# A change to a kernel

A Trainium2 kernel in raw Bass. Each change is traced through the code before it is run; then its result is given, and at the end why.

## The inputs

The reference program's inputs, by name, type and shape:

~~~text
x: float32 [3125, 256]
src: int32 [53125]
dst: int32 [53125]
edge_type_200: int32 [53125]
edge_weight: float32 [53125]
L0_gnn_Ws: float32 [4, 256, 64]
L0_gnn_bs: float32 [4, 64]
L0_gnn_aw: float32 [4, 129]
L0_gnn_ab: float32 [4]
L0_ffn_gate_w: float32 [256, 16]
L0_ffn_gate_b: float32 [16]
L0_ffn_w1: float32 [16, 256, 512]
L0_ffn_w2: float32 [16, 256, 512]
L0_ffn_w3: float32 [16, 512, 256]
L1_gnn_rel_emb: float32 [200, 256]
L1_gnn_weight_neighbor: float32 [256, 256]
L1_gnn_a: float32 [768, 1]
L1_gnn_W3: float32 [768, 768]
L1_gnn_loop_weight: float32 [256, 256]
L1_gnn_evolve_loop_weight: float32 [256, 256]
L1_ffn_attention_mask: float32 [8, 1, 1, 256]
L1_ffn_wr: float32 [256, 1]
L1_ffn_br: float32 [1]
L1_ffn_w1: float32 [256, 1024]
L1_ffn_b1: float32 [1024]
L1_ffn_w2: float32 [1024, 256]
L1_ffn_b2: float32 [256]
~~~

## The kernel

This version passes the check below. Parts that the changes do not touch are left out, as marked.

~~~python
from contextlib import ExitStack
import numpy as np
import concourse.bass as bass
from concourse import mybir
F32 = mybir.dt.float32
I32 = mybir.dt.int32
BF16 = mybir.dt.bfloat16
ALU = mybir.AluOpType
ACT = mybir.ActivationFunctionType
AX = mybir.AxisListType
P = 128
DEPTH = 4
TPG = 4
TPUS = (1, 1)
class Chain:
    def __init__(self, eng, sem):
        self.eng, self.sem, self.n, self.i, self.per = eng, sem, 0, None, 0
# ... lines 18 to 24 left out
        self.i, self.per, self.at, self.start = i, per, self.n, start
# ... lines 26 to 28 left out
def build(nc, a, out):
# ... lines 30 to 39 left out
    KD = D // P
    MT = (2 * N + NE * (P - 1)) // P
# ... lines 42 to 58 left out
    def sb(name, shape, dt=F32, c=ctx):
        return c.enter_context(nc.sbuf_tensor(name, shape, dt))
    def ps(name, shape, c):
        return c.enter_context(nc.psum_tensor(name, shape, F32))
    phase_sems = []
    def sem(name):
        phase_sems.append(nc.alloc_semaphore(name=name))
        return phase_sems[-1]
# ... lines 67 to 70 left out
    X = sb("X", [P, NT, D])
# ... lines 72 to 77 left out
    ident_b = sb("ident_b", [P, P], BF16)
# ... lines 79 to 82 left out
    before = sb("before", [P, P])
# ... lines 84 to 89 left out
    def hold(eng, name):
        eng.sem_inc(turn[name], 1)
    def ring(G, depth):
        def pipeline(eng, ahead, behind, step, besides=()):
            for s in range(-ahead, depth):
                step(s, None)
            at = 1
            for turns, beside in besides:
                with eng.Fori(at, at + turns) as q:
                    for r in range(depth):
                        step(None, (q, r))
                        beside(q, r)
                at += turns
            if at < G // depth - 1:
                with eng.Fori(at, G // depth - 1) as q:
                    for r in range(depth):
                        step(None, (q, r))
            for s in range((G // depth - 1) * depth, G + behind):
                step(s, None)
        def locate(s, dyn, shift):
            if dyn is None:
                g = s + shift
                return None if g < 0 or g >= G else (g, g // depth, g % depth)
            q, r = dyn
            return q * depth + (r + shift), q + (r + shift) // depth, (r + shift) % depth
        def back(eng, s, g, n, per=1, extra=0):
            if not isinstance(g, int) or g - n >= 0:
                eng.wait_ge(s, (g - n + 1) * per + extra)
# ... lines 118 to 137 left out
    class Dense:
# ... lines 139 to 171 left out
        def scalar_std(self, act, i, t0, n):
# ... lines 173 to 175 left out
            nc.scalar.activation(var, var, ACT.Sqrt, bias=eps[:, :], scale=1.0 / D).then_inc(self.std, 1)
# ... lines 177 to 186 left out
        def scaled(self, act, at):
# ... lines 188 to 191 left out
            nc.scalar.activation(self.xn[:, r, :], X[:, bass.ds(t, 1), :].rearrange("p a d -> p (a d)"), ACT.Identity,
                                 bias=norm_of[:, 1, bass.ds(t, 1)], scale=norm_of[:, 3, bass.ds(t, 1)])\
# ... lines 194 to 217 left out
        def run_pe(self, pe, weight):
            def step(s, dyn):
                nxt, now = (self.locate(s, dyn, d) for d in (1, 0))
                if nxt is not None:
                    self.transposes(pe, nxt)
                if now is not None:
                    self.products(pe, now, weight)
# ... lines 225 to 228 left out
        def run_dve(self, dve, use):
            def step(s, dyn):
                soon, now = (self.locate(s, dyn, d) for d in (2, 0))
                if soon is not None:
                    self.norm(dve, soon)
                if now is not None:
                    dve.wait_ge(self.product, now[0] + 1)
                    use(now)
# ... lines 237 to 293 left out
    CB = 25
# ... lines 295 to 302 left out
    TILES = 4 * P
    CHUNKS = TILES * P // CK
    assert E == EP * EC and EC % CB == 0 and N < PIECE and ROWS <= P and NBLK * NB <= 512
    UNITS = [(E + NT * (u * P - 1)) // (u * P) for u in TPUS]
    GROUPS = [-(-n * u // TPG) for n, u in zip(UNITS, TPUS)]
# ... lines 308 to 310 left out
    KINDS = (1, 2)
# ... lines 312 to 317 left out
    unumber = sb("unumber", [P, 4])
# ... lines 319 to 325 left out
    seg_d = [dram(f"edge_rows{l}", (TILES, KINDS[l] * P), BF16) for l in range(2)]
# ... lines 327 to 335 left out
    class EdgeSort:
# ... lines 337 to 458 left out
        def chunks(self, link, work):
# ... lines 460 to 464 left out
            delta, step = by_block(flat[7]), by_block(flat[5])
# ... lines 466 to 555 left out
        def row_hots(self, act, k, rows):
# ... lines 557 to 559 left out
            for c in range(ACT_HOTS):
                ins = nc.scalar.activation(at[:, c, :], iota[0:EP, 0:ROWS], ACT.Abs, scale=-1.0,
                                           bias=self.posf[:, k * CB + c:k * CB + c + 1])
            ins.then_inc(self.spaced, 1)
            act.wait_ge(self.spaced, k - FIRST_HOT + 1)
            nc.scalar.activation(at, at, ACT.Relu, scale=-1.0, bias=ones[0:EP, 0:1]).then_inc(self.row_hot, 1)
# ... lines 566 to 689 left out
    with ExitStack() as c:
# ... lines 691 to 732 left out
        with nc.Block() as block:
            @block.sync
            def _(sp):
# ... lines 736 to 744 left out
                sp.dma_start(awb[:, :, :].rearrange("p h o -> p (h o)"),
                             a["L0_gnn_aw"].rearrange("h o -> (h o)").partition_broadcast(P)).then_inc(wloaded, 16)
                sp.dma_start(biasrow[:, 0:D],
                             a["L0_gnn_bs"].rearrange("h o -> (h o)").partition_broadcast(P)).then_inc(wloaded, 16)
# ... lines 749 to 757 left out
                def store(s, dyn):
                    t, q, r = dn.locate(s, dyn, 0)
                    sp.wait_ge(fready, t + 1)
                    sp.dma_start(table0[bass.ds(t * P, P), :], frow[:, r, :]).then_inc(fstored[r], 16)
# ... lines 762 to 766 left out
            def _(pool):
# ... lines 768 to 791 left out
                g.tensor_copy(ident_b[:, :], ident[:, :]).then_inc(consts, 1)
# ... lines 793 to 802 left out
            def _(dve):
# ... lines 804 to 851 left out
                def features(at):
# ... lines 853 to 857 left out
                    v.tensor_tensor(own_f[0][:, 0, bass.ds(t, 1), :].rearrange("p a h -> p (a h)"),
# ... lines 859 to 895 left out
    end_phase()
    def edge_phase(l, c, table, width, accw, acc, heads, post):
        tag = f"e{l}_"
        tpu = TPUS[l]
        units = TPG // tpu
        rows = sb(tag + "rows", [P, DEPTH, TPG, width + (R // 2 if l else 0)], c=c)
# ... lines 902 to 912 stand in the diff
        names = ("oh_ready", "ohT_ready", "ohR_ready", "off_ready", "own_e", "own_used", "score", "weight", "payload",
                 "summed", "added", "gidx_ready", "counted", "table_done", "acc_zero", "weight_kept")
        S = {n: sem(tag + n) for n in names}
        terms = heads * 3
        seen = sb(tag + "own_of_unit", [P, terms, UNITS_L[l]], BF16, c=c)
        ownT = sb(tag + "own_turned", [NT, terms, P], BF16, c=c)
        at_tile = sb(tag + "at_tile", [NT, UNITS_L[l]], BF16, c=c)
# ... lines 920 to 926 stand in the diff
            @block.sync
            def _(sp):
                if post.get("sync"):
# ... lines 930 to 947 stand in the diff
                def step(s, dyn):
                    at = locate(s, dyn, 0)
                    if at is None:
                        return
                    g, q, r = at
                    back(pool, S["summed"], g, DEPTH)
                    pool.wait_ge(S["gidx_ready"], g + 1)
                    hold(pool, "pool")
                    for t in range(TPG):
                        pool.indirect_dma_start(
                            out=rows[:, r, t, 0:width], out_offset=None, in_=table,
                            in_offset=bass.IndirectOffsetOnAxis(ap=gidx[:, r, t:t + 1], axis=0))\
                            .then_inc(fetched[r], 16)
                pipeline(pool, 0, 0, step)
            @block.vector
            def _(dve):
# ... lines 964 to 966 left out
                v.tensor_scalar(at_tile[:, :], unit_tile[l][0:NT, 0:UNITS_L[l]], unumber[0:NT, 0:1], None, ALU.is_equal)\
# ... lines 968 to 973 left out
                for k in range(terms):
                    dve.wait_ge(own_spread, k + 1)
                    v.tensor_copy(seen[:, k, :], psO[:, 3 if k % 2 else k // 2 % 3, 0:UNITS_L[l]])\
                        .then_inc(own_kept, 1)
                dve.wait_ge(S["acc_zero"], 2)
                if post.get("bulk"):
# ... lines 980 to 995 stand in the diff
                        hold(dve, "dve")
                def tiles_of(at):
                    g, q, r = at
                    hold(dve, "dve")
                    return nc.values_load_multi_w_load_instructions(
                        unit_tile[l][0:1, bass.ds(g * units, units)], engines=[mybir.EngineType.DVE], min_val=0,
                        max_val=NT - 1, skip_runtime_bounds_check_because="starts counted up to a unit, less one")[1]
                def add(at, tiles, j):
# ... lines 1004 to 1008 left out
                    d = acc[:, bass.ds(tiles[j], 1), :].rearrange("p a w -> p (a w)")
                    v.tensor_tensor(d, d, psO[:, units * (r % (4 // units)) + j, 0:accw], ALU.add).then_inc(S["added"], 1)
                def step(s, dyn):
                    nxt, now, last = (locate(s, dyn, d) for d in (2, 0, -2))
                    if last is not None:
                        tiles = tiles_of(last)
                    for j, score in enumerate(post["score"]):
                        if now is not None:
                            score(dve, v, now, rows, psA, sc, S, fetched)
                        if last is not None and j < units:
                            add(last, tiles, j)
                    if now is not None:
                        for payload in post["payload"]:
                            payload(dve, v, now, rows, psA, sc, oh, S)
                    if nxt is not None:
                        onehots(nxt)
                    if s == GROUPS[l] and post.get("dve_after"):
                        post["dve_after"](dve)
                pipeline(dve, 2, 2, step, post.get("dve_besides", ()))
            @block.scalar
            def _(act):
                def indices(at):
                    g, q, r = at
                    if not isinstance(g, int) or g >= DEPTH:
                        act.wait_ge(fetched[r], q * (16 * TPG))
                        hold(act, "act")
                    nc.scalar.activation(gidx[:, r, :], other[l][:, bass.ds(g * TPG, TPG)], ACT.Copy)\
# ... lines 1036 to 1044 stand in the diff
                    nc.scalar.activation(ohT[:, r % 2, :, :], off_row[:, :, :], ACT.Relu, scale=-1.0, bias=ones[:, 0:1])\
                        .then_inc(S["ohT_ready"], 1)
                def step(s, dyn):
                    soon, nxt, now = (locate(s, dyn, d) for d in (3, 2, 0))
                    if now is not None:
                        post["exp"](act, now, rows, psA, sc, S)
                    if soon is not None:
                        indices(soon)
                    if nxt is not None:
                        if l:
                            turned_hots(nxt)
                        post["counts"](act, nxt, rows, oh, S)
                pipeline(act, 3, 0, step, post.get("act_besides", ()))
            @block.tensor
            def _(pe):
                per = min(4, terms)
                for k in range(terms):
                    ins = pe.matmul(psO[0:NT, k // per, k % per * P:(k % per + 1) * P],
                                    own[l][:, :, :, :].rearrange("p t h j -> p t (h j)")[:, :, k], ident_b[:, :],
                                    start=True, stop=True)
                    if k % per == per - 1:
                        ins.then_inc(own_turned, 1)
                pe.wait_ge(tile_marked, 1)
                pe.wait_ge(own_placed, terms // per)
                for k in range(terms):
                    if k >= 2:
                        pe.wait_ge(own_kept, k - 1)
# ... lines 1072 to 1079 stand in the diff
                        if l:
                            pe.wait_ge(S["ohR_ready"], g + 1)
                        back(pe, S["own_used"], g, 2)
                        if post.get("spread"):
                            back(pe, S["payload"], g, 2)
                        hold(pe, "pe")
                        for t in range(TPG):
                            out = psA[:, r % 2, t * 3 * heads:(t + 1) * 3 * heads]
                            ins = pe.matmul(out, ohT[:, r % 2, t, :], seen[:, :, bass.ds(g * units + t // tpu, 1)]
                                            .rearrange("p k a -> p (k a)"), start=True, stop=(l == 0))
                            if l:
                                pe.matmul(out, ohR[:, r % 2, 0, t, :], relcol[:, 0, :], start=False, stop=False)
# ... lines 1092 to 1097 stand in the diff
                        if post.get("spread"):
                            pe.wait_ge(S["weight_kept"], g + 1)
                        pe.wait_ge(S["counted" if l else "oh_ready"], g + 1)
                        for t in range(TPG):
                            u = t // tpu
                            if t % tpu == 0:
                                back(pe, S["added"], g, 4 // units, per=units, extra=u + 1 - units)
# ... lines 1105 to 1111 stand in the diff
        with ExitStack() as c:
            edge_term = sb("edge_term", [P, ST[0], H], c=c)
            awe = sb("awe", [P, H, 2 * O + 1], c=c)
            abb = sb("abb", [P, H], c=c)
            s_score, own_summed = sem("l0_score_steps"), sem("l0_own_summed")
            def l0_sync(sp, S):
                sp.dma_start(awe[:, :, :].rearrange("p h o -> p (h o)"),
                             a["L0_gnn_aw"].rearrange("h o -> (h o)").partition_broadcast(P)).then_inc(S["table_done"], 16)
                sp.dma_start(abb[:, :], a["L0_gnn_ab"].partition_broadcast(P)).then_inc(S["table_done"], 16)
# ... lines 1121 to 1131 left out
            def l0_own(dve, v, at, rows, psA, sc, S, fetched):
                g, q, r = at
                dve.wait_ge(S["own_e"], g + 1)
                v.tensor_reduce(sc[:, r % 2, :, :], psA[:, r % 2, 0:TPG * H * 3]
                                .rearrange("p (t h j) -> p t h j", t=TPG, h=H), AX.X, ALU.add).then_inc(S["own_used"], 1)
            def l0_edge(dve, v, at, rows, psA, sc, S, fetched):
                g, q, r = at
                s = sc[:, r % 2, :, :]
                dve.wait_ge(S["own_used"], g + 1)
                v.tensor_tensor(s, s, edge_term[:, bass.ds(g * TPG, TPG), :], ALU.add).then_inc(own_summed, 1)
            def l0_pair(dve, v, at, rows, psA, sc, S, fetched):
# ... lines 1143 to 1145 left out
                dve.wait_ge(fetched[r], q * (16 * TPG) + 16 * TPG)
                v.tensor_tensor(s, s, rows[:, r, :, D:D + H], ALU.add).then_inc(s_score, 1)
            def l0_clamp(dve, v, at, rows, psA, sc, S, fetched):
# ... lines 1149 to 1152 left out
            def spread(psA, r):
                return psA[:, r % 2, 3 * TPG * H:4 * TPG * H].rearrange("p (t h) -> p t h", t=TPG)
            def l0_exp(act, at, rows, psA, sc, S):
# ... lines 1156 to 1159 left out
                nc.scalar.activation(spread(psA, r), sc[:, r % 2, :, :], ACT.Exp).then_inc(S["weight"], 1)
            apart = sb("apart", [P, TPG, P], c=c)
            spaced = sem("l0_spaced")
            def l0_hot(act, at, rows, oh, S):
                g, q, r = at
                act.wait_ge(S["oh_ready"], g)
                hold(act, "act")
                for t in range(TPG):
                    ins = nc.scalar.activation(apart[:, t, :], iota[:, 0:P], ACT.Abs, scale=-1.0,
                                               bias=seg[0][:, bass.ds(g * TPG + t, 1)])
                ins.then_inc(spaced, 1)
                if not isinstance(g, int) or g >= DEPTH:
                    act.wait_ge(S["summed"], g - (DEPTH - 1))
                act.wait_ge(spaced, g + 1)
                nc.scalar.activation(oh[:, r, :, :], apart[:, :, :], ACT.Relu, scale=-1.0, bias=ones[:, 0:1])\
                    .then_inc(S["oh_ready"], 1)
            def l0_payload(dve, v, at, rows, psA, sc, oh, S):
# ... lines 1177 to 1179 left out
                v.tensor_tensor(f, f, spread(psA, r).unsqueeze(3).to_broadcast([P, TPG, H, O]), ALU.mult)\
# ... lines 1181 to 1183 left out
            HOT_TURNS, RUN_TURNS = NB // 2, NBLK // 2 + 1
            W3_TURNS = 3 * KD // 2
            assert NB % 2 == 0 and DEPTH == 4 and HOT_TURNS + RUN_TURNS + W3_TURNS <= GROUPS[0] // DEPTH - 2
            bucket_marked, block_run = sem("l1_bucket_marked"), sem("l1_block_run")
            nought = ps("nought", [P, 512], c)
            nothing = nought[0:EP, 0:1].to_broadcast([EP, NB * CB])
# ... lines 1190 to 1202 stand in the diff
                if r % 2 == 0:
                    j = (q - (HOT_TURNS + RUN_TURNS)) * 2 + r // 2
                    nc.vector.wait_ge(w3_loaded, 64)
                    hold(nc.vector, "dve")
                    row = w3r[:, bass.ds(j, 1), :].rearrange("p a n -> p (a n)")
                    nc.vector.scalar_tensor_tensor(row, row, 1.0, arow[:, :], ALU.mult, ALU.mult,
                                                   accum_out=wcol[:, bass.ds(j, 1)])
            def l1_hot(q, r):
                if r % 2 == 0:
                    b = (q - 1) * 2 + r // 2
                    hold(nc.vector, "dve")
                    nc.vector.tensor_scalar(es1.hot[:, :, bass.ds(b, 1), :].rearrange("p k a c -> p k (a c)"),
                                            keyb1[:, :].rearrange("p (k c) -> p k c", c=CB),
                                            iota[0:EP, bass.ds(b, 1)], None, ALU.is_equal).then_inc(bucket_marked, 1)
            def l1_runs(q, r):
                n = NB * CB
                if r % 2 == 0:
                    k = (q - (1 + HOT_TURNS)) * 2 + r // 2
                    nc.vector.wait_ge(bucket_marked, NB)
                    hold(nc.vector, "dve")
                    at = bass.ds(k * n, n)
                    nc.vector.tensor_tensor_scan(flat_run[0:EP, at], flat_hot[0:EP, at], nothing,
                                                 0.0, ALU.add, ALU.max).then_inc(block_run, 1)
            def l1_totals(dve):
                n = NB * CB
                at = slice((NBLK - 1) * n, NBLK * n)
                nc.vector.tensor_tensor_scan(flat_run[0:EP, at], flat_hot[0:EP, at], flat_hot[0:EP, at],
                                             0.0, ALU.add, ALU.max).then_inc(block_run, 1)
                dve.wait_ge(block_run, NBLK)
                es1.totals_of_runs()
            edge_phase(0, c, table0, A0, A0, acc0, H,
# ... lines 1234 to 1240 stand in the diff
            dn.leaving = [sem(f"ln1_stored{r}") for r in range(CH)]
            gw = sb("gw", [P, KD, NE], c=c)
            gb = sb("gb", [P, NE], c=c)
            prob = sb("prob", [P, NT, NE], c=c)
            pick = sb("pick", [P, NT, NE], c=c)
            col = sb("col", [P, 8, NT], c=c)
# ... lines 1247 to 1250 left out
            srt.unumber = sb("unumber2", [P, MT], c=c)
            zero = sb("zero", [P, 8, D], c=c)
            psE = ps("sort1_ps", [P, 3, 512], c)
# ... lines 1254 to 1275 left out
            with nc.Block() as block:
                @block.sync
                def _(sp):
                    sp.dma_start(gw[:, :, :], a["L0_ffn_gate_w"].rearrange("(j p) e -> p j e", p=P)).then_inc(gloaded, 16)
                    sp.dma_start(gb[:, :], a["L0_ffn_gate_b"].partition_broadcast(P)).then_inc(gloaded, 16)
# ... lines 1281 to 1287 left out
                    def store(s, dyn):
                        t, q, r = dn.locate(s, dyn, 0)
                        sp.wait_ge(dn.normed, t + 1)
                        sp.dma_start(token_d[bass.ds((t + 1) * P, P), :], dn.xn[:, r, :]).then_inc(dn.leaving[r], 16)
                    dn.pipeline(sp, 0, 0, store)
# ... lines 1293 to 1296 left out
                def _(pool):
                    nc.gpsimd.memset(zero[:, 0, :], 0.0).then_inc(zset, 1)
                    nc.gpsimd.iota(srt.unumber[:, :], [[1, MT]], base=0, channel_multiplier=0,
# ... lines 1300 to 1303 left out
                def _(dve):
# ... lines 1305 to 1311 left out
                    def prepare(i, j):
                        t0 = i * CH
                        at = slice(t0, t0 + CH)
# ... lines 1315 to 1400 left out
                    column, row = psE[:, 0, 0:MT], psE[:, 0, MT:2 * MT]
# ... lines 1402 to 1409 left out
                def _(act):
# ... lines 1411 to 1430 left out
                    for t in range(NT):
                        ins = nc.scalar.activation(second[:, t, :], iota_b[:, 0:P], ACT.Abs, scale=-1.0,
                                                   bias=lowf[:, t:t + 1])
                    ins.then_inc(low_spaced, 1)
                    act.wait_ge(low_spaced, 1)
                    nc.scalar.activation(second, second, ACT.Relu, scale=-1.0, bias=ones[:, 0:1]).then_inc(low_marked, 1)
# ... lines 1437 to 1460 left out
            with ExitStack() as cc:
# ... lines 1462 to 1491 left out
                xland = [sem(f"m_xland{r}") for r in range(DEPTH)]
                wland = [sem(f"m_wland{r}") for r in range(WD)]
                ystored = [sem(f"m_ystored{r}") for r in range(DEPTH)]
# ... lines 1495 to 1509 left out
                pipeline, locate, back = ring(MT, WD)
                with nc.Block() as block:
                    @block.sync
                    def _(sp):
                        def step(s, dyn):
                            t, q, r = locate(s, dyn, 0)
                            back(sp, S["h2"], t, WD)
                            hold(sp, "sp")
                            e = sp.value_load(texp[0:1, bass.ds(t, 1)], min_val=0, max_val=NE - 1)
                            for w, d in ((w1s, a["L0_ffn_w1"]), (w2s, a["L0_ffn_w2"]), (w3s, a["L0_ffn_w3"])):
                                if w is w3s:
                                    back(sp, S["y"], t, WD)
                                sp.dma_start(w[r], d[bass.ds(e, 1), :, :]
                                             .rearrange("e (j p) n -> p (e j) n", p=P)).then_inc(wland[r], 16)
# ... lines 1524 to 1527 left out
                    def _(pool):
                        for s in range(1 - DEPTH, MT + 2):
                            t = s + DEPTH - 1
                            if t < MT:
                                if t >= DEPTH:
                                    pool.wait_ge(S["turned"], t - DEPTH + 1)
                                pool.indirect_dma_start(
                                    out=xs[:, t % DEPTH, :], out_offset=None, in_=token_d,
                                    in_offset=bass.IndirectOffsetOnAxis(ap=slot_row[:, 0, t:t + 1], axis=0))\
                                    .then_inc(xland[t % DEPTH], 16)
                            if s == 0:
                                nc.gpsimd.memset(ordered1, 0.0).then_inc(cleared, 1)
                            if s >= 2:
                                t = s - 2
                                pool.wait_ge(S["y_copied"], t + 1)
                                pool.indirect_dma_start(
                                    out=chosen_d,
                                    out_offset=bass.IndirectOffsetOnAxis(ap=slot_row[:, 1, t:t + 1], axis=0),
                                    in_=ys[:, t % DEPTH, :], in_offset=None).then_inc(ystored[t % DEPTH], 16)
# ... lines 1547 to 1549 left out
                        for r in range(DEPTH):
                            pool.wait_ge(ystored[r], 16 * (MT // DEPTH))
# ... lines 1552 to 1589 left out
                    def _(act):
                        for s in range(-1, MT + 1):
# ... lines 1592 to 1604 left out
                            if s >= 1:
                                t = s - 1
                                act.wait_ge(S["y"], t + 1)
                                if t >= DEPTH:
                                    act.wait_ge(ystored[t % DEPTH], t // DEPTH * 16)
# ... lines 1610 to 1612 left out
                    def _(pe):
                        for s in range(-1, MT + 1):
                            if s + 1 < MT:
                                t = s + 1
                                pe.wait_ge(xland[t % DEPTH], t // DEPTH * 16 + 16)
# ... lines 1618 to 1652 left out
    with ExitStack() as c4:
# ... lines 1654 to 1656 left out
        with ExitStack() as c:
            wl = sb("wl", [P, KD, 2 * D], c=c)
            with ExitStack() as cc:
# ... lines 1660 to 1676 left out
                with nc.Block() as block:
                    @block.sync
                    def _(sp):
# ... lines 1680 to 1690 left out
                        def store(s, dyn):
                            t, q, r = dn.locate(s, dyn, 0)
                            sp.wait_ge(fready, t + 1)
                            sp.dma_start(table1[bass.ds(t * P, P), :], frow[:, r, :]).then_inc(fstored[r], 16)
# ... lines 1695 to 1704 left out
                    def _(dve):
# ... lines 1706 to 1725 left out
                        def mix(t, j):
                            xt, row = (m[:, t, :] for m in (X, token_rows[j]))
                            v.scalar_tensor_tensor(xt, row, wts[:, j, t:t + 1], xt, ALU.mult, ALU.add).then_inc(mixed, 1)
# ... lines 1729 to 1741 left out
                        for s in range(-LEAD, NT + 2):
                            t = s + LEAD
                            prior, last = (dn.locate(s, None, d) for d in (-2, -1))
# ... lines 1745 to 1754 left out
                            if last is not None:
                                rests(last)
# ... lines 1757 to 1771 left out
                    def _(act):
                        def step(s, dyn):
                            now, last, prior = (dn.locate(s, dyn, d) for d in (0, -1, -2))
                            if (s + 3) % CH == 0 and s + 3 < NT:
                                i = (s + 3) // CH
                                dn.scalar_std(act, i, i * CH, CH)
                            if s + 2 >= 0 and s + 2 < NT:
                                act.wait_ge(moved, (s + 2) // CH + 1)
                                dn.scaled(act, dn.locate(s, None, 2))
                            if now is not None:
                                t, q, r = now
                                if not isinstance(t, int) or t >= CH:
                                    act.wait_ge(turned_kept, t - (CH - 1))
                                    hold(act, "act")
                                dn.copy(act, now)
                            if prior is not None:
                                t, q, r = prior
                                act.wait_ge(dn.used, t + 1)
                                nc.scalar.activation(parts[:, r, 2:2 + D], rest1[:, r, :], ACT.Copy)\
                                    .then_inc(mid_ready, 1)
                            if last is not None:
                                t, q, r = last
                                act.wait_ge(dn.product, t + 1)
                                if not isinstance(t, int) or t >= CH:
                                    act.wait_ge(fstored[r], q * 16)
                                hold(act, "act")
                                nc.scalar.activation(frow[:, r, 0:1], dn.psF[:, r % 2, D:D + 1], ACT.Copy)
                                nc.scalar.activation(own_f[1][:, 0, bass.ds(t, 1), :].rearrange("p a h -> p (a h)"),
                                                     dn.psF[:, r % 2, D + 1:W1], ACT.Copy)
                                nc.scalar.activation(parts[:, r, 2 + 2 * D:T1], dn.psF[:, r % 2, 0:D], ACT.Copy)\
                                    .then_inc(high_ready, 1)
                                nc.scalar.activation(loops[:, bass.ds(t, 1), 0:D].rearrange("p a n -> p (a n)"),
                                                     dn.xT[:, r, :, :].rearrange("p j n -> p (j n)"), ACT.Copy)\
                                    .then_inc(turned_kept, 1)
                        ready_table(act, ACT.Sqrt)
                        for s in range(-3, NT + 2):
                            step(s, None)
                    @block.tensor
                    def _(pe):
# ... lines 1811 to 1822 left out
                        def step(s, dyn):
                            nxt, now = (dn.locate(s, dyn, d) for d in (1, 0))
                            if nxt is not None:
                                dn.transposes(pe, nxt)
                            if now is not None:
                                t, q, r = now
                                dn.products(pe, now, wn)
                        dn.pipeline(pe, 1, 0, step)
                end_phase()
            inverse = sb("inverse", [P, 2, TPG], c=c)
            over = sb("one_over_sum", [P, 2, TPG], c=c)
            pipeline, locate, back = ring(GROUPS[1], DEPTH)
            mine = sb("own_sum1", [P, 2, TPG], c=c)
            tail, own_summed, leaked = (sem("l1_" + n) for n in ("tail", "own_summed", "leaked"))
            away = sb("away", [P, TPG, R], BF16, c=c)
            measured = sem("l1_measured")
            def l1_counts(act, at, rows, oh, S):
# ... lines 1840 to 1842 left out
                hold(act, "act")
                for t in range(TPG):
                    ins = nc.scalar.activation(away[:, t, :], iota_b[:, :], ACT.Abs, scale=-1.0,
                                               bias=etype1[:, bass.ds(g * TPG + t, 1)])
                ins.then_inc(measured, 1)
                back(act, S["summed"], g, DEPTH)
                act.wait_ge(measured, g + 1)
                nc.scalar.activation(counts[:, :, T1:T1 + R], away[:, :, :], ACT.Relu, scale=-1.0, bias=ones[:, 0:1])\
                    .then_inc(S["counted"], 1)
            def l1_own(dve, v, at, rows, psA, sc, S, fetched):
                g, q, r = at
                dve.wait_ge(S["own_e"], g + 1)
                v.tensor_reduce(mine[:, r % 2, :], psA[:, r % 2, 0:TPG * 3].rearrange("p (t j) -> p t j", t=TPG),
                                AX.X, ALU.add).then_inc(S["own_used"], 1)
            def l1_pair(dve, v, at, rows, psA, sc, S, fetched):
                g, q, r = at
                s = sc[:, r % 2, :, :]
                dve.wait_ge(S["own_used"], g + 1)
                dve.wait_ge(fetched[r], q * (16 * TPG) + 16 * TPG)
                v.tensor_tensor(s, rows[:, r, :, 0:1], mine[:, r % 2, :].unsqueeze(2), ALU.add).then_inc(own_summed, 1)
            def l1_leak(dve, v, at, rows, psA, sc, S, fetched):
                g, q, r = at
                s = sc[:, r % 2, :, :]
                dve.wait_ge(own_summed, g + 1)
                v.scalar_tensor_tensor(s, s, 0.01, s, ALU.mult, ALU.max).then_inc(leaked, 1)
            def l1_shift(dve, v, at, rows, psA, sc, S, fetched):
# ... lines 1869 to 1872 left out
            def l1_exp(act, at, rows, psA, sc, S):
                g, q, r = at
                act.wait_ge(S["score"], g + 1)
                nc.scalar.activation(over[:, r % 2, :], sc[:, r % 2, :, 0], ACT.Exp, scale=-1.0)
                nc.scalar.activation(sc[:, r % 2, :, :], sc[:, r % 2, :, :], ACT.Exp).then_inc(S["weight"], 1)
            def l1_inverse(dve, v, at, rows, psA, sc, oh, S):
# ... lines 1879 to 1883 left out
            def l1_share(dve, v, at, rows, psA, sc, oh, S):
                g, q, r = at
                dve.wait_ge(tail, g + 1)
                hold(dve, "dve")
                for t in range(TPG):
                    ins = v.tensor_scalar(oh[:, r, t, :], iota_b[:, 0:P], seg[1][:, bass.ds(g * TPG + t, 1)],
                                          inverse[:, r % 2, t:t + 1], ALU.is_equal, ALU.mult)
                ins.then_inc(S["payload"], 1)
            psL = ps("psL", [P, 512], c)
            staged = sb("turned_tile", [P, KD, P], c=c)
            staged_ready, looped, loop_kept = sem("l1_staged"), sem("l1_looped"), sem("l1_loop_kept")
            def l1_act_beside(q, r):
                act = nc.scalar
                tile = loops[:, bass.ds(q - 1, 1), :].rearrange("p a n -> p (a n)")
                if r == 0:
                    hold(act, "act")
                    act.activation(staged[:, :, :].rearrange("p j n -> p (j n)"), tile[:, 0:D], ACT.Copy)\
                        .then_inc(staged_ready, 1)
                if r == 2:
                    act.wait_ge(looped, q)
                    hold(act, "act")
                    act.activation(tile, psL[:, :], ACT.Copy).then_inc(loop_kept, 1)
            def l1_pe_beside(q, r):
                pe = nc.tensor
                if r == 1:
# ... lines 1909 to 1912 left out
                    pe.matmul(psL[:, D:2 * D], ident[:, :], X[:, bass.ds(q - 1, 1), :].rearrange("p a d -> p (a d)"),
# ... lines 1914 to 1917 left out
            def l1_product(pe, out, oh, rows, r, t, start, stop):
                lhs, row = oh[:, r, t, :], rows[:, r, t, :].bitcast(BF16)
                pe.matmul(out[:, 0:A1], lhs, row[:, 2 + 2 * D:T1 + R], start=start, stop=False)
                pe.matmul(out[:, 0:D], lhs, row[:, 2:2 + D], start=False, stop=False)
                return pe.matmul(out[:, 0:D], lhs, row[:, 2 + D:2 + 2 * D], start=False, stop=stop)
            edge_phase(1, c, table1, T1 // 2, A1, acc1, 1,
                       dict(counts=l1_counts, score=(l1_own, l1_pair, l1_leak, l1_shift), exp=l1_exp,
                            payload=(l1_inverse, l1_share), product=l1_product,
                            sync=l1_sync, act_besides=((NT, l1_act_beside),), pe_besides=((NT, l1_pe_beside),)))
        with ExitStack() as c:
# ... lines 1928 to 1931 left out
            psC = ps("psC", [P, 2, 512], c)
            psG = ps("psG", [P, 2, 512], c)
# ... lines 1934 to 1936 left out
            pipeline, locate, back = by_tiles
            with nc.Block() as block:
                @block.vector
                def _(dve):
                    v = nc.vector
                    link = Chain(dve, chain).link
                    def update(s, dyn):
                        t, q, r = locate(s, dyn, 0)
                        b = r % 2
                        at = bass.ds(t, 1)
# ... lines 1947 to 1949 left out
                        hold(dve, "dve")
# ... lines 1951 to 1953 left out
                        if not isinstance(t, int) or t >= 1:
                            dve.wait_ge(updated, t)
                            hold(dve, "dve")
# ... lines 1957 to 1960 left out
                    pipeline(dve, 0, 0, update)
# ... lines 1962 to 1964 left out
                def _(act):
                    def step(s, dyn):
                        soon, nxt = (locate(s, dyn, d) for d in (2, 1))
                        if nxt is not None:
                            t, q, r = nxt
                            act.wait_ge(cturned, t + 1)
                            back(act, gsum, t, CH)
                            nc.scalar.activation(cntT[:, r, 0, :], psC[:, r % 2, 0:P], ACT.Copy)
                            nc.scalar.activation(cntT[0:R - P, r, 1, :], psC[0:R - P, r % 2, P:2 * P], ACT.Copy)\
                                .then_inc(ccopied, 1)
                            act.wait_ge(cready, t + 1)
                            hold(act, "act")
                            nc.scalar.activation(deg[:, 1, bass.ds(t, 1)], deg[:, 0, bass.ds(t, 1)], ACT.Sign)\
                                .then_inc(received, 1)
                        if soon is not None:
                            t, q, r = soon
                            back(act, cturned, t, CH)
                            hold(act, "act")
                            nc.scalar.activation(cnt[:, r, :],
                                                 acc1[:, bass.ds(t, 1), D:A1].rearrange("p a w -> p (a w)"),
                                                 ACT.Copy, accum_out=deg[:, 0, bass.ds(t, 1)]).then_inc(cready, 1)
                    pipeline(act, 2, 0, step)
                @block.tensor
                def _(pe):
                    def step(s, dyn):
                        nxt, now = (locate(s, dyn, d) for d in (1, 0))
                        if nxt is not None:
                            t, q, r = nxt
                            pe.wait_ge(cready, t + 1)
                            bank(pe, ccopied, nxt)
                            pe.transpose(psC[:, r % 2, 0:P], cnt[:, r, 0:P], ident[:, :])
                            pe.transpose(psC[0:R - P, r % 2, P:2 * P], cnt[:, r, P:R], ident[:, :])\
                                .then_inc(cturned, 1)
                        if now is not None:
                            t, q, r = now
                            pe.wait_ge(ccopied, t + 1)
                            bank(pe, added, now)
                            pe.matmul(psG[:, r % 2, 0:D], cntT[:, r, 0, :], relW[:, 0, :], start=True, stop=False)
                            pe.matmul(psG[:, r % 2, 0:D], cntT[0:R - P, r, 1, :], relW[0:R - P, 1, :], start=False,
                                      stop=True).then_inc(gsum, 1)
                    pipeline(pe, 1, 0, step)
            end_phase()
    with ExitStack() as c:
# ... lines 2008 to 2064 left out
        with nc.Block() as block:
            @block.sync
            def _(sp):
                sp.dma_start(wrb[:, :], a["L1_ffn_wr"].rearrange("d o -> (d o)").partition_broadcast(P)).then_inc(wloaded, 16)
                sp.dma_start(brc[:, :], a["L1_ffn_br"].partition_broadcast(P)).then_inc(wloaded, 16)
# ... lines 2070 to 2073 left out
                sp.dma_start(b2[:, :], a["L1_ffn_b2"].partition_broadcast(P)).then_inc(xland, 16)
# ... lines 2075 to 2117 left out
            def _(dve):
# ... lines 2119 to 2174 left out
                v.tensor_scalar(alive, here, way[:, :], 0.0, ALU.subtract, ALU.is_equal).then_inc(marked, 1)
# ... lines 2176 to 2204 left out
                for i in range(NCH):
                    at = slice(i * CH, (i + 1) * CH)
                    v.tensor_tensor(low_hot[:, at, :], placei[:, 1, at].unsqueeze(2).to_broadcast([P, CH, P]),
                                    iota[:, 0:P].unsqueeze(1).to_broadcast([P, CH, P]), ALU.is_equal).then_inc(slotted, 1)
# ... lines 2209 to 2224 left out
            def _(act):
# ... lines 2226 to 2228 left out
                for t in range(NT - OWN_Z):
                    nc.scalar.activation(Z[:, t, 0:D], X[:, t, :], ACT.Identity, bias=norm_of[:, 1, t:t + 1],
                                         scale=norm_of[:, 3, t:t + 1]).then_inc(zready, 1)
# ... lines 2232 to 2239 left out
                for i, tiles in enumerate(chunks):
                    half = len(tiles) * P // 2
                    after = list(chunks[i + 1]) if i + 1 < len(chunks) else []
                    for n in range(NH):
# ... lines 2244 to 2247 left out
                        nc.scalar.activation(hid[:, i % 2, m, h * half:(h + 1) * half], psHid[:, h, 0:half],
                                             ACT.Gelu_apprx_tanh, bias=b1[:, m:m + 1]).then_inc(gelu, 1)
# ... lines 2250 to 2322 left out
~~~

## The check

Each version is built for the chip and then run in the instruction-level simulator with its race detector on. The run must end, and the outputs must be finite and agree with the reference within bounds. A version can fail by a data race, a semaphore race, a deadlock, NaN or inf, wrong values, a read of memory that it has not written, or a refusal by the build. The simulator fills memory that was never written with NaN and refuses most reads of bytes that still belong to an earlier tile. The race detector takes semaphore waits and drains, with what follows from them, as order. Queue order serves between TensorE's matmuls and transposes, except in the row-tile case below; on another engine it does not order a compute instruction's write after an earlier compute instruction's read, whatever the distance. It also counts as data races, when nothing orders them, two engines on one PSUM bank and 32-partition quadrant, reads included; two matmuls from different row tiles of one tiling mode into one bank and quadrant; and two Pool instructions in which different Q7 cores both read or both write the same 16 partitions, the cores being counted from each operand's start partition. A wait on an engine's compute instruction covers its earlier compute instructions. Most reads of SBUF or PSUM bytes last written under another tensor's name are refused, padding included.

## Change 1, to the kernel above

~~~diff
--- before.py
+++ after.py
@@ -902,11 +902,14 @@
         gidx = sb(tag + "gidx", [P, DEPTH, TPG], I32, c=c)
         kinds = KINDS[l]
         oh = sb(tag + "oh", [P, DEPTH, TPG, P], BF16 if l else F32, c=c)
-        erow = sb(tag + "edge_row", [P, DEPTH, TPG, kinds, P], BF16, c=c)
+        edge_rows = sb(tag + "edge_rows", [GROUPS[l], TPG, kinds, P], BF16, c=c)
+        row = ps(tag + "row", [P, kinds, 512], c)
+        spread_ready, rows_loaded = (sem(tag + n) for n in ("row_spread", "edge_rows_loaded"))
         ohR = sb(tag + "relation_hot", [P, 2, 2, TPG, P], BF16, c=c) if l else None
         ohT = sb(tag + "ohT", [P, 2, TPG, P], BF16, c=c)
         off_row = sb(tag + "off_row", [P, TPG, P], BF16, c=c) if l else None
-        psA = ps(tag + "psA", [P, 2, 512], c)
+        psA = ps(tag + "psA", [P, 1, 512], c)[:, 0, :].rearrange("p (b n) -> p b n", b=2) if l else \
+            ps(tag + "psA", [P, 2, 512], c)
         sc = sb(tag + "sc", [P, 2, TPG, heads], c=c) if l else \
             psA[:, :, 256:256 + TPG * heads].rearrange("p b (t h) -> p b t h", t=TPG)
         psO = ps(tag + "psO", [P, 4, 512], c)
@@ -920,7 +923,6 @@
         own_turned, own_placed, own_spread, own_kept, tile_marked = (
             sem(tag + n) for n in ("own_turned", "own_placed", "own_spread", "own_kept", "tile_marked"))
         fetched = [sem(tag + f"rows_landed{r}") for r in range(DEPTH)]
-        row_landed = [sem(tag + f"edge_row_landed{r}") for r in range(DEPTH)]
         chain = sem(tag + "chain")
         pipeline, locate, back = ring(GROUPS[l], DEPTH)
         with nc.Block() as block:
@@ -930,18 +932,10 @@
                     post["sync"](sp, S)
                 else:
                     sp.wait_ge(S["acc_zero"], 2)
-                def step(s, dyn):
-                    at = locate(s, dyn, 0)
-                    if at is None:
-                        return
-                    g, q, r = at
-                    back(sp, S["ohT_ready"], g, DEPTH)
-                    if l:
-                        back(sp, S["ohR_ready"], g, DEPTH)
-                    sp.dma_start(erow[:, r, :, :, :].rearrange("p t k e -> p (t k e)"),
-                                 seg_d[l][bass.ds(g * TPG, TPG), :].rearrange("t w -> (t w)").partition_broadcast(P))\
-                        .then_inc(row_landed[r], 16)
-                pipeline(sp, 0, 0, step, post.get("sync_besides", ()))
+                sp.dma_start(edge_rows[:, :, :, :].rearrange("g t k e -> g t (k e)"),
+                             seg_d[l][0:GROUPS[l] * TPG, :].rearrange("(g t) w -> g t w", t=TPG)).then_inc(rows_loaded, 16)
+                if post.get("sync_after"):
+                    post["sync_after"]()
             @block.gpsimd
             def _(pool):
                 nc.gpsimd.memset(acc[:, NT // 2:, :], 0.0).then_inc(S["acc_zero"], 1)
@@ -980,16 +974,17 @@
                     post["bulk"](dve, S, link)
                 def onehots(at):
                     g, q, r = at
-                    dve.wait_ge(row_landed[r], q * 16 + 16)
+                    dve.wait_ge(spread_ready, g + 1)
                     back(dve, S["own_e"], g, 2)
                     hold(dve, "dve")
                     if l:
                         for k, n in ((0, P), (1, R - P)):
-                            ins = v.tensor_scalar(ohR[0:n, r % 2, k, :, :], erow[0:n, r, :, 1, :],
+                            ins = v.tensor_scalar(ohR[0:n, r % 2, k, :, :], row[0:n, 1, :].rearrange("p (t e) -> p t e", t=TPG),
                                                   unumber[0:n, k:k + 1], None, ALU.is_equal)
                         ins.then_inc(S["ohR_ready"], 1)
                     else:
-                        v.tensor_scalar(ohT[:, r % 2, :, :], erow[:, r, :, 0, :], unumber[:, 0:1], None, ALU.is_equal)\
+                        v.tensor_scalar(ohT[:, r % 2, :, :], row[:, 0, :].rearrange("p (t e) -> p t e", t=TPG),
+                                        unumber[:, 0:1], None, ALU.is_equal)\
                             .then_inc(S["ohT_ready"], 1)
                     if l:
                         back(dve, S["summed"], g, DEPTH)
@@ -1036,9 +1031,9 @@
                         .then_inc(S["gidx_ready"], 1)
                 def turned_hots(at):
                     g, q, r = at
-                    act.wait_ge(row_landed[r], q * 16 + 16)
+                    act.wait_ge(spread_ready, g + 1)
                     act.wait_ge(S["ohT_ready"], g)
-                    nc.scalar.activation(off_row[:, :, :], erow[:, r, :, 0, :], ACT.Abs, scale=-1.0, bias=unumber[:, 0:1])\
+                    nc.scalar.activation(off_row[:, :, :], row[:, 0, :].rearrange("p (t e) -> p t e", t=TPG), ACT.Abs, scale=-1.0, bias=unumber[:, 0:1])\
                         .then_inc(S["off_ready"], 1)
                     back(act, S["own_e"], g, 2)
                     act.wait_ge(S["off_ready"], g + 1)
@@ -1072,8 +1067,19 @@
                     pe.matmul(psO[:, 3 if k % 2 else k // 2 % 3, 0:UNITS_L[l]], ownT[:, k, :], at_tile[:, :],
                               start=True, stop=True).then_inc(own_spread, 1)
                 pe.wait_ge(own_kept, terms)
+                pe.wait_ge(rows_loaded, 16)
+                def spread_row(at):
+                    g, q, r = at
+                    back(pe, S["ohT_ready"], g, 1)
+                    if l:
+                        back(pe, S["ohR_ready"], g, 1)
+                    hold(pe, "pe")
+                    choose = ident_b[0:GROUPS[l], bass.ds(g, 1)].to_broadcast([GROUPS[l], P])
+                    for k in range(kinds):
+                        ins = pe.matmul(row[:, k, :], choose, edge_rows[:, :, k, :], start=True, stop=True)
+                    ins.then_inc(spread_ready, 1)
                 def step(s, dyn):
-                    nxt, last = (locate(s, dyn, d) for d in (1, -1))
+                    soon, nxt, last = (locate(s, dyn, d) for d in (2, 1, -1))
                     if nxt is not None:
                         g, q, r = nxt
                         pe.wait_ge(S["ohT_ready"], g + 1)
@@ -1092,6 +1098,8 @@
                                 ins = pe.matmul(out, ohR[0:R - P, r % 2, 1, t, :], relcol[0:R - P, 1, :], start=False,
                                                 stop=True)
                         ins.then_inc(S["own_e"], 1)
+                    if soon is not None:
+                        spread_row(soon)
                     if last is not None:
                         g, q, r = last
                         pe.wait_ge(S["payload"], g + 1)
@@ -1105,7 +1113,7 @@
                             ins = post["product"](pe, psO[:, units * (r % (4 // units)) + u, :], oh, rows, r, t,
                                                   t % tpu == 0, t % tpu == tpu - 1)
                         ins.then_inc(S["summed"], 1)
-                pipeline(pe, 1, 1, step, post.get("pe_besides", ()))
+                pipeline(pe, 2, 1, step, post.get("pe_besides", ()))
         end_phase()
     with ExitStack() as c2:
         acc0 = sb("acc0", [P, NT, A0], c=c2)
@@ -1190,13 +1198,12 @@
             w3r = sb("w3_rows", [P, 3 * KD, 3 * D], c=c)
             arow = sb("a_row", [P, 3 * D], c=c)
             w3_loaded = sem("l1_w3_loaded")
-            def l1_w3_load(q, r):
+            def l1_w3_load():
                 sp = nc.sync
-                if r == 0:
-                    sp.dma_start(arow[:, :], a["L1_gnn_a"].rearrange("n o -> (n o)").partition_broadcast(P))\
-                        .then_inc(w3_loaded, 16)
-                else:
-                    at = slice((r - 1) * KD, r * KD)
+                sp.dma_start(arow[:, :], a["L1_gnn_a"].rearrange("n o -> (n o)").partition_broadcast(P))\
+                    .then_inc(w3_loaded, 16)
+                for j in range(3):
+                    at = slice(j * KD, (j + 1) * KD)
                     sp.dma_start(w3r[:, at, :], a["L1_gnn_W3"].rearrange("(j p) n -> p j n", p=P)[:, at, :])\
                         .then_inc(w3_loaded, 16)
             def l1_w3_sums(q, r):
@@ -1234,7 +1241,7 @@
                        dict(sync=l0_sync, bulk=l0_bulk, counts=l0_hot, score=(l0_own, l0_edge, l0_pair, l0_clamp), exp=l0_exp,
                             payload=(l0_payload,), spread=True, product=l0_product,
                             dve_besides=((HOT_TURNS, l1_hot), (RUN_TURNS - 1, l1_runs), (W3_TURNS, l1_w3_sums)),
-                            sync_besides=((1, l1_w3_load),), dve_after=l1_totals))
+                            sync_after=l1_w3_load, dve_after=l1_totals))
         with ExitStack() as c:
             XN = sb("XN", [P, NT, D], c=c)
             dn = Dense("ln1", c, NE)
~~~

### Trace

1. The hunks in order.
- Allocation: SBUF ring `erow` gives way to SBUF `edge_rows` [GROUPS[l], TPG, kinds, P] bf16 and PSUM `row` [P, kinds, 512]. New semaphores are `spread_ready` and `rows_loaded`.
- `psA` for l=1 becomes one bank viewed as two halves of 256 columns; l=0 keeps two banks.
- `row_landed` is removed.
- SP: the per-group broadcast loop becomes one DMA from `seg_d[l]`, followed by `sync_after`.
- DVE `onehots` waits on `spread_ready` and reads `row[0:n, 1, :]` (l=1) or `row[:, 0, :]` (l=0).
- ACT `turned_hots` waits on `spread_ready` and reads `row[:, 0, :]`.
- PE gains a wait on `rows_loaded` and `spread_row`, with `locate` shifts (2, 1, -1) and `pipeline(pe, 2, 1, ...)`.
- `l1_w3_load` becomes four DMAs, passed as `sync_after`.

2. PSUM space. A [P, 512] fp32 row is one 2 KiB bank and there are 8 banks. For l=0: `nought` 1, `row` 1, `psA` 2, `psO` 4, total 8. For l=1: `psL` 1, `row` 2, `psA` 1, `psO` 4, total 8. The printed tensors fit exactly. Whether a left-out scope holds another live PSUM tensor is not shown.

3. The new DMA. The destination is [g, t, kinds·128], and the source `seg_d[l][0:GROUPS[l]*TPG, :]` has rows of KINDS[l]·128 elements, so the shapes agree. The old loop read rows g·4 to g·4+3 for g below GROUPS[l], the same range. TILES = 512 gives GROUPS ≤ 128 for that range, so the partition count is legal. It keeps the old position behind `post["sync"]` or the `acc_zero` wait. The dropped waits on `ohT_ready` and `ohR_ready` guarded reuse of `erow` slots; `edge_rows` is written once and read only after `pe.wait_ge(rows_loaded, 16)`.

4. `l1_w3_load`: one `arow` DMA plus three `w3r` DMAs increment `w3_loaded` by 16 each, giving 64, which matches `nc.vector.wait_ge(w3_loaded, 64)`. Only the full count meets that wait.

5. Operands of `spread_row`. `choose` is column g of `ident_b`, bf16, over GROUPS[l] partitions, broadcast to 128 columns. The moving operand `edge_rows[:, :, k, :]` is bf16 with 4·128 = 512 elements, and the output is one bank. The result is `row[m, k, n] = edge_rows[g, n]` on every partition, an exact one-hot product and equal to the old broadcast. `ident_b` was written before the phase and the prologue matmuls already read it. Inside `Fori` the stationary operand has a register offset and a zero step; on this form the Trainium skill does not say, and the verdict does not rest on it.

6. Does `row`, single-buffered, get overwritten too early? `back(pe, S["ohT_ready"], g, 1)` waits for `ohT_ready` ≥ g, which covers group g-1. For l=0 that increment sits on the DVE read of `row`. For l=1 it sits on the Relu, which follows `act.wait_ge(S["off_ready"], g + 1)` and so follows the Abs that read `row[:, 0, :]`. `back(pe, S["ohR_ready"], g, 1)` covers both DVE reads of bank 1. The readers wait for `spread_ready` ≥ g+1, incremented on the last matmul, and matmuls complete in program order. ACT reads bank 0 of `row` and DVE bank 1, so they never share a bank. The PE write of group g is ordered after both readers of g-1 and before both readers of g.

7. Deadlock by hand, l=0. PE s=-2: spread(0), no wait. DVE s=-2: onehots(0) gives `ohT_ready`=1. PE s=-1: own_e(0), then spread(1), which needs `ohT_ready` ≥ 1. DVE s=-1: onehots(1). PE s=0: own_e(1), spread(2). DVE s=0: score(0), payload(0), onehots(2), which needs `spread_ready` ≥ 3 and `own_e` ≥ 1, both met. Middle trip s=10: PE runs own_e(11), needing onehots(11) from DVE step 9, then spread(12), then summed(9), needing payload(9) from DVE step 9. DVE step 10 needs `spread_ready` ≥ 13, and PE's `payload` waits before that spread need only payload(9), from DVE step 9. The last trips have `soon` as None, and `spread_ready` ends at GROUPS. For l=1, ACT step s needs spread(s+2) from PE step s, which needs `ohT_ready` ≥ s+2 from ACT step s-1. No cycle forms.

8. `psA` for l=1. Half `r % 2` is columns 0–255 or 256–511 of one bank, across all four quadrants. PE writes `psA[:, r % 2, t*3:(t+1)*3]` for group g+1 at step g. DVE reads `psA[:, r % 2, 0:TPG * 3]` in `l1_own` for group g at step g. The Trainium skill, page "PSUM — Partial Sum Buffer", states that two engines on one bank and quadrant collide even at disjoint columns. Before the change the halves were separate banks and `back(pe, S["own_used"], g, 2)` sufficed. Is read(g) now ordered against write(g+1)?

9. First trips. Write(1), PE s=0, waits on `ohT_ready` ≥ 2, `ohR_ready` ≥ 2, and `back(..., own_used, 1, 2)`, which is skipped since 1-2 < 0. Read(0), DVE s=0, waits on `own_e` ≥ 1 only, which covers write(0). `ohR_ready` = 2 comes from onehots(1) at DVE s=-1, issued before `l1_own(0)`, so it covers nothing of read(0). `ohT_ready` = 2 comes from ACT s=-1, after waits on `spread_ready` and on ACT's own earlier instructions, none of which follows `own_used` = 1. DVE learns of `own_e` ≥ 2 only later. Neither access is ordered before the other.

10. Middle trip. Write(11) at PE s=10 waits on `own_used` ≥ (11-2+1) = 10, which covers read(9). The previous PE step waited on `payload` ≥ 9 for group 8, and `ohR_ready` ≥ 12 comes from the end of DVE step 9. `ohT_ready` ≥ 12 comes from ACT step 9, whose exp waited on `score` ≥ 10, group 9. Read(10) is at DVE step 10, waiting on `own_e` ≥ 11, which is write(10). Write(11) and read(10) are both released once DVE step 9 ends. `hold` only increments a `turn` semaphore and adds no wait in the printed lines. The same gap stands for the final pair, write(G-1) against read(G-2). This is a bank conflict between TensorE and VectorE on every group.

11. Accumulation flags in the shared bank. Each `start=True` clears the bank's bits but not its data. Each three-matmul group closes before the next opens, so the sums of the other half survive. Values would be right apart from the conflict. For l=0 `psA` still has two banks and its waits are unchanged.

12. Weighing. Space, counts, the `row` handshake and the schedule close in steps 2 to 7. A refusal of the broadcast stationary operand would come earlier, but no printed line establishes it. The unordered pair of steps 9 and 10 is present on every schedule, from the first groups of the l=1 phase. The forecast is a data race on the `psA` bank between the PE write for group g+1 and the `l1_own` read for group g.

Verdict before the run: it fails with a data race (chance of passing: 5 in 100).

### Result

The version failed with a data race.

~~~text
PsumBankConflict: PSUM bank conflict (core 0): PE WRITE(e1_psA) and the earlier DVE READ(e1_psA) both use PSUM bank 3, partitions 0-31, and nothing orders them: the earlier instruction is DVE instruction #2303 and engine PE is only synchronized with DVE instructions through #2302.
Prior Instruction I-12374 : DVE TensorReduce wait:S[e1_own_e]>=1 out=[dt.float32@own_sum1_set:[[8, 128], [1, 4]]] in=[dt.float32@e1_psA_set:[[512, 128], [3, 4], [1, 3]]] op=AluOpType.add axis=AxisListType.X  update:S[e1_own_used]++1
Current Instruction I-13930 :  PE Matmult out=[dt.float32@e1_psA_set+256:[[512, 128], [1, 3]]] in=[dt.bfloat16@e1_own_of_unit_set+4:[[1320, 128], [440, 3]], dt.bfloat16@e1_ohT_set+512:[[1024, 128], [1, 128]]] start_tensor_calc=True stop_tensor_calc=False tile_size=(128, 128) tile_position=(0, 0) 
~~~

## Trying a fix

Steps 8 and 9 found this: DVE #2303, the TensorReduce raising `own_used`, reads half 0 of `e1_psA`; the matmul at +256 writes group 1, with PE synchronized only through #2302. The `own_used` wait must cover group g-1 when `l` is 1, because the halves now share bank 3.

~~~diff
--- before.py
+++ after.py
@@ -1086,5 +1086,5 @@
                         if l:
                             pe.wait_ge(S["ohR_ready"], g + 1)
-                        back(pe, S["own_used"], g, 2)
+                        back(pe, S["own_used"], g, 1 if l else 2)
                         if post.get("spread"):
                             back(pe, S["payload"], g, 2)
~~~

For l=1, write(g+1) now waits for `own_used` ≥ g+1, so it follows read(g); `own_e` orders write(g) before read(g). The new risk is a cycle, but the new wait in PE step s is only for `l1_own(s)`, the first score of DVE step s. That needs `own_e` from PE step s-1 and the end of DVE step s-1, itself fed by PE and ACT steps up to s-1. No space changes. A later fault hidden in the l=1 phase remains possible. Chance of passing: 88 in 100.

The patched version passed the check.

The passing run confirms the missing order: write(g+1) now follows read(g), and no deadlock or second fault shows. It cures the fault and keeps `row`, the single load and the one-bank `psA`. Given up for l=1 is the overlap of the own-term matmuls with `l1_own` of the group before; l=0 keeps its distance of two. The patched version was not run on a chip.

## Why change 1 failed

The Trainium skill, page "PSUM — Partial Sum Buffer", gives the rule: two engines may not access one bank and quadrant at once, even at different columns. On a chip an overlap raises `PSUM_COLLISION` and can return wrong data to the reader (not run).

Before the change `r % 2` chose separate banks, so a wait reaching two groups back was enough.

The trace in hindsight. Steps 8 and 9 decided it and hold; step 10 carries the same gap through the middle trips.

Step 2 rested on left-out scopes, and step 5 left open the register-offset, zero-step `choose`. The build accepted both, and the patched version passed with them.

To carry over. When a double-buffered PSUM tile is folded from two banks into column halves of one bank, recheck every wait that reaches two groups back. Accesses of two different engines to one bank and quadrant must be ordered, whatever their columns and whether they read or write. Here these are the TensorE write of one group and the VectorE read of the group before.
